# A change to a kernel

A Trainium2 kernel in raw Bass. Each change is traced through the code before it is run; then its result is given, and at the end why.

## The inputs

From the reference program:

~~~python
kernel_name = 'mk_xattn_ffn_d1_seqx_r8_b8fdf1'
~~~

The reference program's inputs, by name, type and shape:

~~~text
x: float32 [64, 64, 128]
ctx_1024: float32 [64, 64, 128]
L0_xattn_Wq: float32 [128, 128]
L0_xattn_bq: float32 [128]
L0_xattn_Wkv: float32 [256, 128]
L0_xattn_bkv: float32 [256]
L0_xattn_q_gamma: float32 [8]
L0_xattn_k_gamma: float32 [8]
L0_ffn_w1: float32 [128, 512]
L0_ffn_b1: float32 [512]
L0_ffn_w2: float32 [512, 128]
L0_ffn_b2: float32 [128]
~~~

## The kernel

This version passes the check below. Parts that the changes do not touch are left out, as marked.

~~~python
from contextlib import ExitStack
import concourse.bass as bass
from concourse import mybir
F32 = mybir.dt.float32
F16 = mybir.dt.float16
I32 = mybir.dt.int32
ALU = mybir.AluOpType
ACT = mybir.ActivationFunctionType
AX = mybir.AxisListType
P = 128
BATCH, SEQ, DIM = 64, 64, 128
TOKENS = BATCH * SEQ
HEADS, DH = 16, 8
FF = 512
TILES = TOKENS // P
STEPS = TILES // 2
PAIRS = HEADS // 2
ROWS = 32
KT = HEADS * ROWS // P
VW = 16
GT = 4
GROUPS = TILES // GT
GTOK = GT * P
CH = FF // P
UNITS = 2
UW = CH // UNITS * GTOK
LN_EPS = 1e-5
RMS_EPS = 1.1920928955078125e-07
FIX = 256.0
ROUND = 12582912.0
SEG = 64
def xattn_ffn(nc, x_d, ctx_d, wq_d, bq_d, wkv_d, bkv_d, gq_d, gk_d, w1_d, b1_d, w2_d, b2_d, out_d):
# ... lines 33 to 37 left out
    def runs(n, count):
        return not isinstance(n, int) or 0 <= n < count
    ctx = ExitStack()
    with ctx:
        def sb(name, shape, dt=F32):
            return ctx.enter_context(nc.sbuf_tensor(name, shape, dt))
        def ps(name, shape, dt=F32):
            return ctx.enter_context(nc.psum_tensor(name, shape, dt))
        ident = sb("ident", [P, P])
        ident16 = sb("ident16", [P, P], F16)
        ones16 = sb("ones16", [P, P], F16)
        ln_eps = sb("ln_eps", [P, GT])
        minus_half = sb("minus_half", [P, GT])
        rms_eps = sb("rms_eps", [P, 1])
        round_c = sb("round_c", [P, 1])
        round_out = sb("round_out", [P, 1])
        gelu_lo = sb("gelu_lo", [P, 1])
# ... lines 55 to 67 left out
        B_Q, B_K, B_1, B_2, B_END = 0, DIM, 2 * DIM, 2 * DIM + FF, 3 * DIM + FF
        b_rows = sb("b_rows", [3, B_END])
# ... lines 70 to 74 left out
        x_all = sb("x_all", [P, TOKENS])
        c_in = [sb(f"c_in{k}", [P, 2, DIM]) for k in range(2)]
        stats = sb("stats", [P, GT, 6])
        moments = sb("moments", [P, GT, 2])
        var_eps = sb("var_eps", [P, GT])
        rstd = sb("rstd", [P, GT])
        xn = sb("xn", [P, 2, DIM])
        xcT = sb("xcT", [P, 2, 2, P])
        qk_sq = sb("qk_sq", [P, 2, 2, DIM])
        ms = sb("ms", [P, 4 * HEADS])
# ... lines 85 to 88 left out
        partsT = [sb(f"partsT{t}", [P, 2, KT, P], F16) for t in range(2)]
# ... lines 90 to 94 left out
        xn2 = sb("xn2", [P, GT, DIM])
# ... lines 96 to 98 left out
        frac = [sb(f"frac{u}", [P, UW], I32) for u in range(UNITS)]
        g_lo = [sb(f"g_lo{u}", [P, UW]) for u in range(UNITS)]
        g_hi = [sb(f"g_hi{u}", [P, UW]) for u in range(UNITS)]
        rise = [sb(f"rise{u}", [P, UW]) for u in range(UNITS)]
        act_q = [sb(f"act_q{u}", [P, UW // GTOK, GTOK]) for u in range(UNITS)]
        ffr = sb("ffr", [P, GTOK])
# ... lines 105 to 107 left out
        bank_qkT = ps("bank_qkT", [P, 1024], F16)
        bank_o = ps("bank_o", [P, 512])
        banks_s = [ps(f"banks_s{t}", [P, 1024]) for t in range(2)]
        def bank_s(i):
            return banks_s[i // 2][:, 512 * (i % 2):512 * (i % 2 + 1)]
        names = """w_loaded identity_set identity_ready consts_set consts_ready blocks_zeroed blocks_set
            w_transposed w_ready setup_dve setup_done
            x_loaded c_loaded c_free ln_stats ln_moments ln_var ln_rstd xn_centred xn_ready
            in_t in_t_copied qk_proj qk_squared ms_ready ms_logged rms_ready qk_normed q_scaled
            hi_ready hi2_ready lo_ready parts_t parts_t_copied scores_ready probs_ready v_proj v_evac
            pv_done outT_copied out_back den_ready attn_ready x1_ready
            f_stats f_moments f_var f_rstd xn2_centred xn2_ready x2_t x2_t_copied h_proj hz_ready
            seg_ready frac_ready glo_ready ghi_ready rise_ready slope_done gelu_done actq_ready
            ff_proj ffr_ready y_ready y_stored""".split()
        S = {n: ctx.enter_context(nc.semaphore(n)) for n in names}
        def wait(eng, name, value):
            if not isinstance(value, int) or value > 0:
                eng.wait_ge(S[name], value)
        def wait_alone(eng, name, value):
            wait(eng, name, value)
            if not isinstance(value, int):
                eng.nop(nofuse=True)
        block = ctx.enter_context(nc.Block())
        def tok(step_or_group, tile, tiles_per):
            return bass.ds((step_or_group * tiles_per + tile) * P, P)
        W_LOADS = 13
        SETUP_DVE = 15
        LOOP_FROM, LOOP_TO = 2, STEPS - 4
        F_FROM, F_TO = 2, GROUPS - 3
        @block.sync
        def _(sp):
            def load_x(s):
                wait(sp, "x_loaded", s * 16)
                sp.dma_start(x_all[:, bass.ds(s * 2 * P, 2 * P)].rearrange("p (t d) -> p t d", t=2),
                             x_tok[:, bass.ds(s * 2, 2), :]).then_inc(S["x_loaded"], 16)
            def load_c(s, par):
                wait(sp, "c_loaded", s * 16)
                wait(sp, "c_free", s * 16 if not isinstance(s, int) or s > 1 else 0)
                sp.dma_start(c_in[par][:], c_tok[:, bass.ds(s * 2, 2), :]).then_inc(S["c_loaded"], 16)
            load_x(0)
            load_c(0, 0)
            load_x(1)
            load_c(1, 1)
            load_x(2)
            load_x(3)
            with sp.Fori(1, STEPS // 2 - 1) as j:
                load_c(2 * j, 0)
                load_x(2 * j + 2)
                load_c(2 * j + 1, 1)
                load_x(2 * j + 3)
            load_c(STEPS - 2, 0)
            load_c(STEPS - 1, 1)
            with sp.Fori(0, GROUPS) as g:
                sp.wait_ge(S["y_ready"], g + 1)
                sp.dma_start(out_tok[:, bass.ds(g * GT, GT), :], y_out[:].rearrange("p (t d) -> p t d", t=GT)).then_inc(S["y_stored"], 16)
            sp.wait_ge(S["y_stored"], 16 * GROUPS)
        @block.gpsimd
        def _(pool):
            g = nc.gpsimd
            g.memset(ident[:], 0.0).then_inc(S["identity_set"], 1)
            pool.wait_ge(S["identity_set"], 1)
            g.affine_select(out=ident[:], in_=ident[:], compare_op=ALU.not_equal, fill=1.0, base=0,
                            pattern=[[-1, P]], channel_multiplier=1).then_inc(S["identity_ready"], 1)
            g.memset(ln_eps[:], LN_EPS).then_inc(S["consts_set"], 1)
            g.memset(minus_half[:], -0.5).then_inc(S["consts_set"], 1)
            pool.wait_ge(S["consts_set"], 2)
            def layer_norm(out, x_cols, n, sems, count):
                var_done, rstd_done, centred, done = (S[name] for name in sems)
                g.tensor_tensor(var_eps[:, 0:n], moments[:, 0:n, 1], ln_eps[:, 0:n], ALU.add).then_inc(var_done, 1)
                g.tensor_tensor(out, x_all[:, x_cols].rearrange("p (t d) -> p t d", t=n),
                                moments[:, 0:n, 0:1].to_broadcast([P, n, DIM]), ALU.subtract).then_inc(centred, 1)
                pool.wait_ge(var_done, count)
                g.tensor_tensor(rstd[:, 0:n], var_eps[:, 0:n], minus_half[:, 0:n], ALU.pow).then_inc(rstd_done, 1)
                pool.wait_ge(centred, count)
                pool.wait_ge(rstd_done, count)
                g.tensor_tensor(out, out, rstd[:, 0:n].unsqueeze(2).to_broadcast([P, n, DIM]), ALU.mult).then_inc(done, 1)
            def norm_x(s):
                wait(pool, "ln_moments", 2 * s + 2)
                wait(pool, "in_t", s)
                layer_norm(xn[:], bass.ds(s * 2 * P, 2 * P), 2, ("ln_var", "ln_rstd", "xn_centred", "xn_ready"), s + 1)
            def scale_q(s):
                wait(pool, "qk_normed", s + 1)
                q = qk_hat[:, :, 0, :].rearrange("p t (h d) -> p t h d", d=DH)
                g.tensor_tensor(q, q, gqk[:, :].unsqueeze(1).unsqueeze(1).to_broadcast([P, 2, HEADS, DH]),
                                ALU.mult).then_inc(S["q_scaled"], 1)
            def lows(s):
                wait(pool, "hi_ready", s + 1)
                wait(pool, "parts_t", 2 * s)
                for which, slot in ((0, 1), (1, 2)):
                    g.tensor_tensor(parts[:, :, which, :, slot, :],
                                    qk_hat[:, :, which, :].rearrange("p t (h d) -> p t h d", d=DH),
                                    parts[:, :, which, :, 0, :], ALU.subtract).then_inc(S["lo_ready"], 1)
            def residual(s):
                wait(pool, "attn_ready", 2 * (s + 1))
                xs = x_all[:, bass.ds(s * 2 * P, 2 * P)]
                g.tensor_tensor(xs, xs, attn[:], ALU.add).then_inc(S["x1_ready"], 1)
            def step(s):
                if runs(s + 1, STEPS):
                    scale_q(s + 1)
                if runs(s + 1, STEPS):
                    lows(s + 1)
                if runs(s + 3, STEPS):
                    norm_x(s + 3)
                if runs(s - 1, STEPS):
                    residual(s - 1)
            step(-3)
            g.tensor_copy(ident16[:], ident[:]).then_inc(S["consts_ready"], 1)
            g.memset(ones16[:], 1.0).then_inc(S["consts_ready"], 1)
            g.memset(b_parts[:], 0.0).then_inc(S["blocks_zeroed"], 1)
            g.memset(parts[:, :, :, :, :, :].rearrange("p t q h s d -> p (t q h s d)"), 0.0).then_inc(S["blocks_zeroed"], 1)
            for k in range(2):
                g.memset(v_blk[k][:, :, :, :, :].rearrange("p b q h e -> p (b q h e)"), 0.0).then_inc(S["blocks_zeroed"], 1)
            pool.wait_ge(S["blocks_zeroed"], 4)
            for k in range(2):
                for half in range(2):
                    wait(pool, "blocks_set", 2 * k + half)
                    g.memset(v_blk[k][64 * half:64 * half + 64, :, :, half, DH:DH + 1].rearrange("p b q e -> p b (q e)"), 1.0).then_inc(S["blocks_set"], 1)
            pool.wait_ge(S["blocks_set"], 4)
            step(-2)
            pool.wait_ge(S["setup_done"], 1)
            for s in range(-1, LOOP_FROM):
                step(s)
# ... lines 230 to 233 left out
                step(s)
            def f_norm(gr):
                wait(pool, "f_moments", GT * (gr + 1))
                wait(pool, "x2_t", gr)
                layer_norm(xn2[:], bass.ds(gr * GTOK, GTOK), GT, ("f_var", "f_rstd", "xn2_centred", "xn2_ready"), gr + 1)
            def f_rise(gr, u):
                n = UNITS * gr + u
                wait(pool, "ghi_ready", n + 1)
                wait(pool, "glo_ready", n + 1)
                wait(pool, "actq_ready", n - 1)
                g.tensor_tensor(rise[u][:], g_hi[u][:], g_lo[u][:], ALU.subtract).then_inc(S["rise_ready"], 1)
            def group(gr):
                for u in range(UNITS):
                    if runs(gr, GROUPS):
                        f_rise(gr, u)
                if runs(gr + 3, GROUPS):
                    f_norm(gr + 3)
            for gr in range(-3, F_FROM):
                group(gr)
            with pool.Fori(F_FROM, F_TO) as gr:
                group(gr)
            for gr in range(F_TO, GROUPS):
                group(gr)
        @block.scalar
        def _(act):
# ... lines 259 to 269 left out
            def copy_in(s):
                wait(act, "in_t", s + 1)
                wait(act, "v_proj", s)
                a.activation(xcT[:].rearrange("p a t n -> p (a t n)"), bank_in[:], ACT.Copy).then_inc(S["in_t_copied"], 1)
            def square(s):
                wait(act, "qk_proj", s + 1)
                wait(act, "ms_ready", s)
                a.activation(qk_sq[:].rearrange("p t q d -> p (t q d)"), bank_qk[:], ACT.Square).then_inc(S["qk_squared"], 1)
            def rms(s):
                wait(act, "ms_ready", s + 1)
                a.activation(ms_ln[:], ms[:], ACT.Ln, bias=rms_eps[:], scale=1.0 / DH).then_inc(S["ms_logged"], 1)
                wait(act, "ms_logged", s + 1)
                wait(act, "qk_normed", s)
                a.activation(rms_inv[:], ms_ln[:], ACT.Exp, scale=-0.5).then_inc(S["rms_ready"], 1)
            def copy_parts(s, t):
                wait(act, "parts_t", 2 * s + t + 1)
                wait(act, "scores_ready", 4 * s)
                a.activation(partsT[t][:].rearrange("p q k n -> p (q k n)"), bank_qkT[:], ACT.Copy).then_inc(S["parts_t_copied"], 1)
            def copy_outT(s):
                wait(act, "pv_done", s + 1)
                wait(act, "out_back", s)
                a.activation(outT[:].rearrange("p t g n -> p (t g n)"), bank_o[:], ACT.Copy).then_inc(S["outT_copied"], 1)
            def exps(s, i):
                wait(act, "scores_ready", 4 * s + i + 1)
                wait(act, "pv_done", s)
                a.activation(probs[i][:].rearrange("p t g n -> p (t g n)"), bank_s(i), ACT.Exp).then_inc(S["probs_ready"], 1)
            def step(s):
                if runs(s, STEPS):
                    copy_parts(s, 0)
                    copy_parts(s, 1)
                if runs(s - 1, STEPS):
                    copy_outT(s - 1)
                if runs(s + 2, STEPS):
                    copy_in(s + 2)
                if runs(s, STEPS):
                    exps(s, 0)
                    exps(s, 1)
                if runs(s + 2, STEPS):
                    square(s + 2)
                if runs(s, STEPS):
                    exps(s, 2)
                    exps(s, 3)
                if runs(s + 2, STEPS):
                    rms(s + 2)
            act.wait_ge(S["setup_dve"], 5)
            for s in range(-2, LOOP_FROM):
                step(s)
# ... lines 317 to 322 left out
            def copy_x2(gr):
                wait(act, "x2_t", gr + 1)
                wait(act, "h_proj", UNITS * gr)
                a.activation(x2T[:], bank_in[:], ACT.Copy).then_inc(S["x2_t_copied"], 1)
            def round_hidden(gr, u):
                n = UNITS * gr + u
                wait(act, "h_proj", n + 1)
                wait(act, "frac_ready", n - 1)
                a.activation(hz[u][:], banks_s[u][:], ACT.Identity, bias=round_c[:]).then_inc(S["hz_ready"], 1)
            def gelu(gr, u):
                n = UNITS * gr + u
                wait(act, "seg_ready", n + 1)
                wait(act, "gelu_done", n - 1)
                wait(act, "rise_ready", n - 1)
                a.activation(g_lo[u][:], seg0[u][:], ACT.Gelu, bias=gelu_lo[:], scale=1.0 / FIX).then_inc(S["glo_ready"], 1)
                a.activation(g_hi[u][:], seg0[u][:], ACT.Gelu, bias=gelu_hi[:], scale=1.0 / FIX).then_inc(S["ghi_ready"], 1)
            def round_out_ff(gr):
                wait(act, "ff_proj", gr + 1)
                wait(act, "y_ready", gr)
                a.activation(ffr[:], bank_o[:], ACT.Identity, bias=round_out[:], scale=1.0 / FIX).then_inc(S["ffr_ready"], 1)
            def group(gr):
                if runs(gr, GROUPS):
                    gelu(gr, 0)
                if runs(gr + 2, GROUPS):
                    copy_x2(gr + 2)
                if runs(gr + 1, GROUPS):
                    round_hidden(gr + 1, 0)
                if runs(gr, GROUPS):
                    gelu(gr, 1)
                if runs(gr + 1, GROUPS):
                    round_hidden(gr + 1, 1)
                if runs(gr - 1, GROUPS):
                    round_out_ff(gr - 1)
            for gr in range(-2, F_FROM):
                group(gr)
            with act.Fori(F_FROM, F_TO) as gr:
                group(gr)
# ... lines 360 to 362 left out
        def _(dve):
# ... lines 364 to 367 left out
            def ln_statistics(s):
                wait(dve, "x_loaded", (s + 1) * 16)
                for t in range(2):
                    v.bn_stats(stats[:, t, :], x_all[:, tok(s, t, 2)]).then_inc(S["ln_stats"], 1)
            def ln_aggregate(s):
                wait(dve, "xn_ready", s)
                wait_alone(dve, "ln_stats", 2 * s + 2)
                for t in range(2):
                    v.bn_aggr(moments[:, t, :], stats[:, t, :]).then_inc(S["ln_moments"], 1)
            def mean_square(s):
                wait(dve, "qk_squared", s + 1)
                wait(dve, "ms_logged", s)
                v.tensor_reduce(ms[:], qk_sq[:].rearrange("p t q (h d) -> p (t q h) d", d=DH), AX.X, ALU.add).then_inc(S["ms_ready"], 1)
# ... lines 381 to 387 left out
            def highs(s):
                wait(dve, "q_scaled", s + 1)
                wait(dve, "parts_t", 2 * s)
                hat = qk_hat[:].rearrange("p t q (h d) -> p (t q) h d", d=DH)
                v.tensor_copy(parts[:, :, :, :, 0, :].rearrange("p t q h d -> p (t q) h d"), hat).then_inc(S["hi_ready"], 1)
                for which, slot in ((0, 2), (1, 1)):
                    v.tensor_copy(parts[:, :, which, :, slot, :],
                                  qk_hat[:, :, which, :].rearrange("p t (h d) -> p t h d", d=DH)).then_inc(S["hi2_ready"], 1)
            def bias_v(s, par):
                wait(dve, "v_proj", s + 1)
                wait(dve, "pv_done", s - 1)
                for half in range(2):
                    rows = slice(64 * half, 64 * half + 64)
                    v.tensor_tensor(v_blk[par][rows, :, :, half, 0:DH],
                                    bank_in[rows, 0:4 * 64].rearrange("p (b q d) -> p b q d", b=4, d=DH),
                                    bv_rep[rows, :, :, :].rearrange("p i g d -> p (i g) d").unsqueeze(1).to_broadcast([64, 4, PAIRS, DH]),
                                    ALU.add).then_inc(S["v_evac"], 1)
            def heads_out(s):
                wait(dve, "out_back", s + 1)
                wait(dve, "x1_ready", s)
                o = bank_o[:].rearrange("p (a i h e) -> p a i h e", i=4, h=2, e=VW)
                v.reciprocal(den_inv[:], bank_o[:].rearrange("p (c e) -> p c e", e=VW)[:, :, DH]).then_inc(S["den_ready"], 1)
                wait(dve, "den_ready", s + 1)
                for half in range(2):
                    v.tensor_tensor(attn[:].rearrange("p (a h i d) -> p a h i d", h=2, i=4, d=DH)[:, :, half],
                                    o[:, :, :, half, 0:DH],
                                    den_inv[:].rearrange("p (a i h) -> p a i h", i=4, h=2)[:, :, :, half].unsqueeze(3).to_broadcast([P, 4, 4, DH]),
                                    ALU.mult).then_inc(S["attn_ready"], 1)
            def step(s, par):
                if runs(s + 1, STEPS):
                    normalise(s + 1)
                if runs(s + 3, STEPS):
                    ln_statistics(s + 3)
                if runs(s + 1, STEPS):
                    highs(s + 1)
                    bias_v(s + 1, 1 - par)
                if runs(s + 3, STEPS):
                    ln_aggregate(s + 3)
                if runs(s - 1, STEPS):
                    heads_out(s - 1)
                if runs(s + 2, STEPS):
                    mean_square(s + 2)
            step(-3, 1)
            dve.wait_ge(S["w_loaded"], 16 * 10)
            dve.wait_ge(S["identity_ready"], 1)
            kv = bkv_rep[:].rearrange("p (h d e) -> p h d e", d=DH, e=2)
            done = 5
            def setup(instruction, then=True):
                nonlocal done
                instruction.then_inc(S["setup_dve"], 1)
                done += 1
                if then:
                    dve.wait_ge(S["setup_dve"], done)
            setup(v.tensor_tensor(gqk[:], gq_rep[:], gk_rep[:], ALU.mult))
            v.tensor_scalar(gqk[:], gqk[:], float(DH) ** -0.5, None, ALU.mult).then_inc(S["setup_done"], 1)
            for half in range(2):
                rows = slice(64 * half, 64 * half + 64)
                for gg in range(2):
                    h0 = 8 * gg + 4 * half
                    setup(v.tensor_copy(bv_rep[rows, :, gg, :], kv[rows, h0:h0 + 4, :, 1]), then=False)
            v.tensor_scalar(w1[:], w1[:], FIX, None, ALU.mult).then_inc(S["setup_done"], 1)
            setup(v.tensor_copy(b_rows[:, B_K:B_1].rearrange("p (h d) -> p h d", d=DH), kv[0:3, :, :, 0]), then=False)
            setup(v.tensor_scalar(b_rows[:, B_1:B_END], b_rows[:, B_1:B_END], FIX, None, ALU.mult))
            setup(v.tensor_copy(b_hi[:], b_rows[:]))
            setup(v.tensor_tensor(b_rest[:], b_rows[:], b_hi[:], ALU.subtract))
            setup(v.tensor_copy(b_mid[:], b_rest[:]))
# ... lines 454 to 470 left out
            for s in range(LOOP_TO, STEPS + 1):
                step(s, s % 2)
            def f_statistics(gr):
                wait(dve, "f_moments", GT * gr)
                wait(dve, "x1_ready", GT // 2 * (gr + 1))
                for t in range(GT):
                    v.bn_stats(stats[:, t, :], x_all[:, tok(gr, t, GT)]).then_inc(S["f_stats"], 1)
            def f_aggregate(gr):
                wait(dve, "xn2_ready", gr)
                wait_alone(dve, "f_stats", GT * (gr + 1))
                for t in range(GT):
                    v.bn_aggr(moments[:, t, :], stats[:, t, :]).then_inc(S["f_moments"], 1)
            def f_segments(gr, u):
                n = UNITS * gr + u
                wait(dve, "hz_ready", n + 1)
                wait(dve, "ghi_ready", n - 1)
                v.tensor_scalar(seg0[u][:].bitcast(I32), hz[u][:].bitcast(I32), -SEG, None, ALU.bitwise_and).then_inc(S["seg_ready"], 1)
                v.tensor_scalar(frac[u][:], hz[u][:].bitcast(I32), SEG - 1, None, ALU.bitwise_and).then_inc(S["frac_ready"], 1)
            def f_slope(gr, u):
                n = UNITS * gr + u
                wait(dve, "rise_ready", n + 1)
                wait(dve, "frac_ready", n + 1)
                v.scalar_tensor_tensor(rise[u][:], rise[u][:], FIX / SEG, frac[u][:], ALU.mult, ALU.mult).then_inc(S["slope_done"], 1)
            def f_interpolate(gr, u):
                n = UNITS * gr + u
                wait(dve, "slope_done", n + 1)
                v.scalar_tensor_tensor(rise[u][:], g_lo[u][:], FIX, rise[u][:], ALU.mult, ALU.add).then_inc(S["gelu_done"], 1)
            def f_round(gr, u):
                n = UNITS * gr + u
                wait(dve, "gelu_done", n + 1)
                wait(dve, "ff_proj", gr)
                v.tensor_scalar(act_q[u][:].rearrange("p c n -> p (c n)"), rise[u][:], ROUND, ROUND, ALU.add, ALU.subtract).then_inc(S["actq_ready"], 1)
            def f_out(gr):
                wait(dve, "ffr_ready", gr + 1)
                wait(dve, "y_stored", 16 * gr)
                v.scalar_tensor_tensor(y_out[:], ffr[:], ROUND / FIX, x_all[:, bass.ds(gr * GTOK, GTOK)],
                                       ALU.subtract, ALU.add).then_inc(S["y_ready"], 1)
            def group(gr):
                for u in range(UNITS):
                    if runs(gr - 1, GROUPS):
                        f_slope(gr - 1, u)
                    if u == 0 and runs(gr + 3, GROUPS):
                        f_statistics(gr + 3)
                    if u == 1 and runs(gr - 2, GROUPS):
                        f_out(gr - 2)
                    if runs(gr - 1, GROUPS):
                        f_interpolate(gr - 1, u)
                    if runs(gr, GROUPS):
                        f_segments(gr, u)
                    if runs(gr - 1, GROUPS):
                        f_round(gr - 1, u)
                    if u == 0 and runs(gr + 3, GROUPS):
                        f_aggregate(gr + 3)
            for gr in range(-3, F_FROM):
                group(gr)
            with dve.Fori(F_FROM, F_TO) as gr:
                group(gr)
# ... lines 528 to 530 left out
        def _(pe):
# ... lines 532 to 538 left out
            def bias(out, b0, stop=False):
                t_.matmul(out, ones16[:], b_parts[:, b0:b0 + DIM], start=True, stop=stop)
            def transpose_in(s, par):
                wait(pe, "c_loaded", (s + 1) * 16)
                wait(pe, "v_evac", 2 * s)
                for t in range(2):
                    last = t_.transpose(bank_in[:, P * (2 + t):P * (3 + t)], c_in[par][:, t, :], ident[:])
                last.then_inc(S["c_free"], 32 if isinstance(s, int) and s == 0 else 16)
                wait(pe, "xn_ready", s + 1)
                for t in range(2):
                    last = t_.transpose(bank_in[:, P * t:P * t + P], xn[:, t, :], ident[:])
                last.then_inc(S["in_t"], 1)
# ... lines 551 to 560 left out
            def project_v(s):
                wait(pe, "in_t_copied", s + 1)
                for half in range(2):
                    w = wvT[:, half, :, :, :].rearrange("p i g d -> p (i g d)")
                    for b in range(4):
                        last = t_.matmul(bank_in[64 * half:64 * half + 64, 64 * b:64 * b + 64],
                                         xcT[:, 1, b // 2, 64 * (b % 2):64 * (b % 2) + 64], w, start=True, stop=True)
                last.then_inc(S["v_proj"], 1)
            def transpose_parts(s, t):
                if t == 0:
                    wait(pe, "hi_ready", s + 1)
                    wait(pe, "hi2_ready", 2 * s + 2)
                    wait(pe, "lo_ready", 2 * s + 2)
                wait(pe, "parts_t_copied", 2 * s + t)
                for which in range(2):
                    rows = parts[:, t, which, :, :, :].rearrange("p h s d -> p (h s d)")
                    for k in range(KT):
                        c0 = (which * KT + k) * P
                        last = t_.transpose(bank_qkT[:, c0:c0 + P], rows[:, P * k:P * k + P], ident16[:])
                last.then_inc(S["parts_t"], 1)
            def scores(s, i):
                if i == 0:
                    wait(pe, "parts_t_copied", 2 * s + 2)
                wait(pe, "probs_ready", 4 * s + i - 3)
                rg = slice(ROWS * i, ROWS * i + ROWS)
                for t in range(2):
                    for k in range(KT):
                        half, gg = k % 2, k // 2
                        for b in range(2):
                            cols, c0 = slice(64 * b, 64 * b + 64), (2 * t + gg) * P + 64 * b
                            last = t_.matmul(bank_s(i)[64 * half:64 * half + 64, c0:c0 + 64],
                                             partsT[t][rg, 1, k, cols], partsT[t][rg, 0, k, cols],
                                             start=True, stop=True, tile_position=(ROWS * i, 64 * half))
                last.then_inc(S["scores_ready"], 1)
            def times_v(s, t, par):
                if t == 0:
                    wait(pe, "probs_ready", 4 * s + 4)
                    wait(pe, "v_evac", 2 * s + 2)
                    wait(pe, "attn_ready", 2 * s)
                for gg in range(2):
                    for b in range(2):
                        for i in range(4):
                            c0 = (2 * t + gg) * P + 64 * b
                            last = t_.matmul(bank_o[ROWS * i:ROWS * i + ROWS, c0:c0 + 64],
                                             v_blk[par][:, 2 * t + b, 2 * i + gg, :, :].rearrange("p h e -> p (h e)"),
                                             probs[i][:, t, gg, 64 * b:64 * b + 64],
                                             start=True, stop=True, tile_position=(0, ROWS * i))
                if t == 1:
                    last.then_inc(S["pv_done"], 1)
            def out_back(s):
                wait(pe, "outT_copied", s + 1)
                for a in range(4):
                    last = t_.transpose(bank_o[:, P * a:P * a + P], outT[:, a // 2, a % 2, :], ident[:])
                last.then_inc(S["out_back"], 1)
            def step(s, par):
                if runs(s, STEPS):
                    transpose_parts(s, 0)
                if runs(s - 1, STEPS):
                    times_v(s - 1, 0, 1 - par)
                if runs(s, STEPS):
                    transpose_parts(s, 1)
                if runs(s - 1, STEPS):
                    times_v(s - 1, 1, 1 - par)
                if runs(s + 2, STEPS):
                    transpose_in(s + 2, par)
                if runs(s, STEPS):
                    scores(s, 0)
                    scores(s, 1)
                if runs(s - 1, STEPS):
                    out_back(s - 1)
                if runs(s + 2, STEPS):
                    project_qk(s + 2)
                if runs(s, STEPS):
                    scores(s, 2)
                    scores(s, 3)
                if runs(s + 2, STEPS):
                    project_v(s + 2)
            pe.wait_ge(S["w_ready"], 7)
            pe.wait_ge(S["consts_ready"], 2)
            pe.wait_ge(S["setup_done"], 3)
# ... lines 641 to 647 left out
            for s in range(LOOP_TO, STEPS + 1):
                step(s, s % 2)
            def transpose_x2(gr):
                wait(pe, "xn2_ready", gr + 1)
                wait(pe, "x2_t_copied", gr)
                for t in range(GT):
                    last = t_.transpose(bank_in[:, P * t:P * t + P], xn2[:, t, :], ident[:])
                last.then_inc(S["x2_t"], 1)
            def hidden(gr, u):
                n = UNITS * gr + u
# ... lines 658 to 666 left out
            def down(gr):
                wait(pe, "ffr_ready", gr)
                for t in range(GT):
                    out = bank_o[:, DIM * t:DIM * t + DIM]
                    bias(out, B_2)
                    if t == 0:
                        wait(pe, "actq_ready", UNITS * (gr + 1))
                    for c in range(CH):
                        last = t_.matmul(out, act_q[c // 2][:, c % 2, P * t:P * t + P], w2[:, c, :],
                                         start=False, stop=(c == CH - 1))
                last.then_inc(S["ff_proj"], 1)
            def group(gr):
                if runs(gr + 1, GROUPS):
                    hidden(gr + 1, 0)
                    hidden(gr + 1, 1)
                if runs(gr + 2, GROUPS):
                    transpose_x2(gr + 2)
                if runs(gr - 1, GROUPS):
                    down(gr - 1)
# ... lines 686 to 693 left out
_INS = ['x', 'ctx_1024', 'L0_xattn_Wq', 'L0_xattn_bq', 'L0_xattn_Wkv', 'L0_xattn_bkv', 'L0_xattn_q_gamma',
        'L0_xattn_k_gamma', 'L0_ffn_w1', 'L0_ffn_b1', 'L0_ffn_w2', 'L0_ffn_b2']
_OUTS = [((BATCH, SEQ, DIM), 'float32')]
def kernel(**inputs):
# ... lines 698 to 703 left out
    for name in _INS:
        a = _np.ascontiguousarray(inputs[name])
        arrays[f"in_{name}_dram"] = a
        args.append(nc.dram_tensor(f"in_{name}_dram", a.shape, _mybir.dt.from_np(a.dtype), kind="ExternalInput").ap())
    for i, (shape, dtype) in enumerate(_OUTS):
        dt = _mybir.dt.from_np(_np.dtype(dtype))
        args.append(nc.dram_tensor(f"out_{i}_dram", shape, dt, kind="ExternalOutput").ap())
# ... lines 711 to 714 left out
~~~

## The check

Each version is built for the chip and then run in the instruction-level simulator with its race detector on. The run must end, and the outputs must be finite and agree with the reference within bounds. A version can fail by a data race, a semaphore race, a deadlock, NaN or inf, wrong values, a read of memory that it has not written, or a refusal by the build. The simulator fills memory that was never written with NaN and refuses most reads of bytes that still belong to an earlier tile.

## Change 1, to the kernel above

~~~diff
--- before.py
+++ after.py
@@ -48,6 +48,7 @@
         ones16 = sb("ones16", [P, P], F16)
         ln_eps = sb("ln_eps", [P, GT])
         minus_half = sb("minus_half", [P, GT])
+        minus_one = sb("minus_one", [P, GT])
         rms_eps = sb("rms_eps", [P, 1])
         round_c = sb("round_c", [P, 1])
         round_out = sb("round_out", [P, 1])
@@ -78,6 +79,8 @@
         moments = sb("moments", [P, GT, 2])
         var_eps = sb("var_eps", [P, GT])
         rstd = sb("rstd", [P, GT])
+        minus_mean = sb("minus_mean", [P, GT])
+        shift = sb("shift", [P, GT])
         xn = sb("xn", [P, 2, DIM])
         xcT = sb("xcT", [P, 2, 2, P])
         qk_sq = sb("qk_sq", [P, 2, 2, DIM])
@@ -114,10 +117,10 @@
             w_transposed w_ready setup_dve setup_done
             x_loaded c_loaded c_free ln_stats ln_moments ln_var ln_rstd xn_centred xn_ready
             in_t in_t_copied qk_proj qk_squared ms_ready ms_logged rms_ready qk_normed q_scaled
-            hi_ready hi2_ready lo_ready parts_t parts_t_copied scores_ready probs_ready v_proj v_evac
+            hi_ready hi2_ready lo_ready parts_t parts_t_copied0 parts_t_copied1 scores_ready probs_ready v_proj v_evac
             pv_done outT_copied out_back den_ready attn_ready x1_ready
-            f_stats f_moments f_var f_rstd xn2_centred xn2_ready x2_t x2_t_copied h_proj hz_ready
-            seg_ready frac_ready glo_ready ghi_ready rise_ready slope_done gelu_done actq_ready
+            f_stats f_moments f_var f_neg f_rstd f_shift xn2_ready x2_t x2_t_copied h_proj hz_ready
+            seg_ready frac_ready glo_ready ghi_ready rise_ready slope0_done slope1_done gelu0_done gelu1_done actq0_ready actq1_ready
             ff_proj ffr_ready y_ready y_stored""".split()
         S = {n: ctx.enter_context(nc.semaphore(n)) for n in names}
         def wait(eng, name, value):
@@ -133,7 +136,7 @@
         W_LOADS = 13
         SETUP_DVE = 15
         LOOP_FROM, LOOP_TO = 2, STEPS - 4
-        F_FROM, F_TO = 2, GROUPS - 3
+        F_FROM, F_TO = 2, GROUPS - 4
         @block.sync
         def _(sp):
             def load_x(s):
@@ -170,7 +173,8 @@
                             pattern=[[-1, P]], channel_multiplier=1).then_inc(S["identity_ready"], 1)
             g.memset(ln_eps[:], LN_EPS).then_inc(S["consts_set"], 1)
             g.memset(minus_half[:], -0.5).then_inc(S["consts_set"], 1)
-            pool.wait_ge(S["consts_set"], 2)
+            g.memset(minus_one[:], -1.0).then_inc(S["consts_set"], 1)
+            pool.wait_ge(S["consts_set"], 3)
             def layer_norm(out, x_cols, n, sems, count):
                 var_done, rstd_done, centred, done = (S[name] for name in sems)
                 g.tensor_tensor(var_eps[:, 0:n], moments[:, 0:n, 1], ln_eps[:, 0:n], ALU.add).then_inc(var_done, 1)
@@ -202,15 +206,14 @@
                 xs = x_all[:, bass.ds(s * 2 * P, 2 * P)]
                 g.tensor_tensor(xs, xs, attn[:], ALU.add).then_inc(S["x1_ready"], 1)
             def step(s):
+                if runs(s + 2, STEPS):
+                    norm_x(s + 2)
                 if runs(s + 1, STEPS):
                     scale_q(s + 1)
-                if runs(s + 1, STEPS):
                     lows(s + 1)
-                if runs(s + 3, STEPS):
-                    norm_x(s + 3)
                 if runs(s - 1, STEPS):
                     residual(s - 1)
-            step(-3)
+            step(-2)
             g.tensor_copy(ident16[:], ident[:]).then_inc(S["consts_ready"], 1)
             g.memset(ones16[:], 1.0).then_inc(S["consts_ready"], 1)
             g.memset(b_parts[:], 0.0).then_inc(S["blocks_zeroed"], 1)
@@ -223,7 +226,6 @@
                     wait(pool, "blocks_set", 2 * k + half)
                     g.memset(v_blk[k][64 * half:64 * half + 64, :, :, half, DH:DH + 1].rearrange("p b q e -> p b (q e)"), 1.0).then_inc(S["blocks_set"], 1)
             pool.wait_ge(S["blocks_set"], 4)
-            step(-2)
             pool.wait_ge(S["setup_done"], 1)
             for s in range(-1, LOOP_FROM):
                 step(s)
@@ -234,25 +236,36 @@
                 step(s)
             def f_norm(gr):
                 wait(pool, "f_moments", GT * (gr + 1))
-                wait(pool, "x2_t", gr)
-                layer_norm(xn2[:], bass.ds(gr * GTOK, GTOK), GT, ("f_var", "f_rstd", "xn2_centred", "xn2_ready"), gr + 1)
+                wait(pool, "xn2_ready", GT * gr)
+                g.tensor_tensor(var_eps[:], moments[:, :, 1], ln_eps[:], ALU.add).then_inc(S["f_var"], 1)
+                g.tensor_tensor(minus_mean[:], moments[:, :, 0], minus_one[:], ALU.mult).then_inc(S["f_neg"], 1)
+                pool.wait_ge(S["f_var"], gr + 1)
+                g.tensor_tensor(rstd[:], var_eps[:], minus_half[:], ALU.pow).then_inc(S["f_rstd"], 1)
+                pool.wait_ge(S["f_neg"], gr + 1)
+                pool.wait_ge(S["f_rstd"], gr + 1)
+                g.tensor_tensor(shift[:], minus_mean[:], rstd[:], ALU.mult).then_inc(S["f_shift"], 1)
             def f_rise(gr, u):
                 n = UNITS * gr + u
                 wait(pool, "ghi_ready", n + 1)
                 wait(pool, "glo_ready", n + 1)
-                wait(pool, "actq_ready", n - 1)
+                wait(pool, ("actq0_ready", "actq1_ready")[u], gr)
                 g.tensor_tensor(rise[u][:], g_hi[u][:], g_lo[u][:], ALU.subtract).then_inc(S["rise_ready"], 1)
+            def f_interpolate1(gr):
+                wait(pool, "slope1_done", gr + 1)
+                g.tensor_tensor(rise[1][:], g_lo[1][:], rise[1][:], ALU.add).then_inc(S["gelu1_done"], 1)
             def group(gr):
-                for u in range(UNITS):
-                    if runs(gr, GROUPS):
-                        f_rise(gr, u)
                 if runs(gr + 3, GROUPS):
                     f_norm(gr + 3)
+                if runs(gr - 1, GROUPS):
+                    f_interpolate1(gr - 1)
+                if runs(gr, GROUPS):
+                    f_rise(gr, 0)
+                    f_rise(gr, 1)
             for gr in range(-3, F_FROM):
                 group(gr)
             with pool.Fori(F_FROM, F_TO) as gr:
                 group(gr)
-            for gr in range(F_TO, GROUPS):
+            for gr in range(F_TO, GROUPS + 1):
                 group(gr)
         @block.scalar
         def _(act):
@@ -281,10 +294,10 @@
                 wait(act, "ms_logged", s + 1)
                 wait(act, "qk_normed", s)
                 a.activation(rms_inv[:], ms_ln[:], ACT.Exp, scale=-0.5).then_inc(S["rms_ready"], 1)
-            def copy_parts(s, t):
-                wait(act, "parts_t", 2 * s + t + 1)
+            def copy_parts(s):
+                wait(act, "parts_t", 2 * s + 1)
                 wait(act, "scores_ready", 4 * s)
-                a.activation(partsT[t][:].rearrange("p q k n -> p (q k n)"), bank_qkT[:], ACT.Copy).then_inc(S["parts_t_copied"], 1)
+                a.activation(partsT[0][:].rearrange("p q k n -> p (q k n)"), bank_qkT[:], ACT.Copy).then_inc(S["parts_t_copied0"], 1)
             def copy_outT(s):
                 wait(act, "pv_done", s + 1)
                 wait(act, "out_back", s)
@@ -294,23 +307,22 @@
                 wait(act, "pv_done", s)
                 a.activation(probs[i][:].rearrange("p t g n -> p (t g n)"), bank_s(i), ACT.Exp).then_inc(S["probs_ready"], 1)
             def step(s):
+                if runs(s + 1, STEPS):
+                    square(s + 1)
                 if runs(s, STEPS):
-                    copy_parts(s, 0)
-                    copy_parts(s, 1)
+                    copy_parts(s)
+                if runs(s + 1, STEPS):
+                    rms(s + 1)
                 if runs(s - 1, STEPS):
                     copy_outT(s - 1)
-                if runs(s + 2, STEPS):
-                    copy_in(s + 2)
                 if runs(s, STEPS):
                     exps(s, 0)
                     exps(s, 1)
                 if runs(s + 2, STEPS):
-                    square(s + 2)
+                    copy_in(s + 2)
                 if runs(s, STEPS):
                     exps(s, 2)
                     exps(s, 3)
-                if runs(s + 2, STEPS):
-                    rms(s + 2)
             act.wait_ge(S["setup_dve"], 5)
             for s in range(-2, LOOP_FROM):
                 step(s)
@@ -324,6 +336,12 @@
                 wait(act, "x2_t", gr + 1)
                 wait(act, "h_proj", UNITS * gr)
                 a.activation(x2T[:], bank_in[:], ACT.Copy).then_inc(S["x2_t_copied"], 1)
+            def norm_x2(gr):
+                wait(act, "f_shift", gr + 1)
+                wait(act, "x2_t", gr)
+                for t in range(GT):
+                    a.activation(xn2[:, t, :], x_all[:, tok(gr, t, GT)], ACT.Identity,
+                                 bias=shift[:, t:t + 1], scale=rstd[:, t:t + 1]).then_inc(S["xn2_ready"], 1)
             def round_hidden(gr, u):
                 n = UNITS * gr + u
                 wait(act, "h_proj", n + 1)
@@ -332,28 +350,27 @@
             def gelu(gr, u):
                 n = UNITS * gr + u
                 wait(act, "seg_ready", n + 1)
-                wait(act, "gelu_done", n - 1)
+                wait(act, ("gelu0_done", "gelu1_done")[u], gr)
                 wait(act, "rise_ready", n - 1)
                 a.activation(g_lo[u][:], seg0[u][:], ACT.Gelu, bias=gelu_lo[:], scale=1.0 / FIX).then_inc(S["glo_ready"], 1)
                 a.activation(g_hi[u][:], seg0[u][:], ACT.Gelu, bias=gelu_hi[:], scale=1.0 / FIX).then_inc(S["ghi_ready"], 1)
             def round_out_ff(gr):
                 wait(act, "ff_proj", gr + 1)
                 wait(act, "y_ready", gr)
-                a.activation(ffr[:], bank_o[:], ACT.Identity, bias=round_out[:], scale=1.0 / FIX).then_inc(S["ffr_ready"], 1)
+                a.activation(ffr[:], bank_o[:], ACT.Identity, bias=round_out[:]).then_inc(S["ffr_ready"], 1)
             def group(gr):
                 if runs(gr, GROUPS):
+                    round_hidden(gr, 0)
+                    round_hidden(gr, 1)
                     gelu(gr, 0)
+                    gelu(gr, 1)
                 if runs(gr + 2, GROUPS):
                     copy_x2(gr + 2)
-                if runs(gr + 1, GROUPS):
-                    round_hidden(gr + 1, 0)
-                if runs(gr, GROUPS):
-                    gelu(gr, 1)
-                if runs(gr + 1, GROUPS):
-                    round_hidden(gr + 1, 1)
+                if runs(gr + 3, GROUPS):
+                    norm_x2(gr + 3)
                 if runs(gr - 1, GROUPS):
                     round_out_ff(gr - 1)
-            for gr in range(-2, F_FROM):
+            for gr in range(-3, F_FROM):
                 group(gr)
             with act.Fori(F_FROM, F_TO) as gr:
                 group(gr)
@@ -393,6 +410,10 @@
                 for which, slot in ((0, 2), (1, 1)):
                     v.tensor_copy(parts[:, :, which, :, slot, :],
                                   qk_hat[:, :, which, :].rearrange("p t (h d) -> p t h d", d=DH)).then_inc(S["hi2_ready"], 1)
+            def copy_parts(s):
+                wait(dve, "parts_t", 2 * s + 2)
+                wait(dve, "scores_ready", 4 * s)
+                v.tensor_copy(partsT[1][:].rearrange("p q k n -> p (q k n)"), bank_qkT[:]).then_inc(S["parts_t_copied1"], 1)
             def bias_v(s, par):
                 wait(dve, "v_proj", s + 1)
                 wait(dve, "pv_done", s - 1)
@@ -415,18 +436,18 @@
                                     ALU.mult).then_inc(S["attn_ready"], 1)
             def step(s, par):
                 if runs(s + 1, STEPS):
+                    mean_square(s + 1)
                     normalise(s + 1)
+                if runs(s, STEPS):
+                    copy_parts(s)
+                if runs(s + 1, STEPS):
+                    bias_v(s + 1, 1 - par)
+                    highs(s + 1)
+                if runs(s - 1, STEPS):
+                    heads_out(s - 1)
                 if runs(s + 3, STEPS):
                     ln_statistics(s + 3)
-                if runs(s + 1, STEPS):
-                    highs(s + 1)
-                    bias_v(s + 1, 1 - par)
-                if runs(s + 3, STEPS):
                     ln_aggregate(s + 3)
-                if runs(s - 1, STEPS):
-                    heads_out(s - 1)
-                if runs(s + 2, STEPS):
-                    mean_square(s + 2)
             step(-3, 1)
             dve.wait_ge(S["w_loaded"], 16 * 10)
             dve.wait_ge(S["identity_ready"], 1)
@@ -447,7 +468,7 @@
                     setup(v.tensor_copy(bv_rep[rows, :, gg, :], kv[rows, h0:h0 + 4, :, 1]), then=False)
             v.tensor_scalar(w1[:], w1[:], FIX, None, ALU.mult).then_inc(S["setup_done"], 1)
             setup(v.tensor_copy(b_rows[:, B_K:B_1].rearrange("p (h d) -> p h d", d=DH), kv[0:3, :, :, 0]), then=False)
-            setup(v.tensor_scalar(b_rows[:, B_1:B_END], b_rows[:, B_1:B_END], FIX, None, ALU.mult))
+            setup(v.tensor_scalar(b_rows[:, B_1:B_2], b_rows[:, B_1:B_2], FIX, None, ALU.mult))
             setup(v.tensor_copy(b_hi[:], b_rows[:]))
             setup(v.tensor_tensor(b_rest[:], b_rows[:], b_hi[:], ALU.subtract))
             setup(v.tensor_copy(b_mid[:], b_rest[:]))
@@ -476,7 +497,7 @@
                 for t in range(GT):
                     v.bn_stats(stats[:, t, :], x_all[:, tok(gr, t, GT)]).then_inc(S["f_stats"], 1)
             def f_aggregate(gr):
-                wait(dve, "xn2_ready", gr)
+                wait(dve, "f_shift", gr)
                 wait_alone(dve, "f_stats", GT * (gr + 1))
                 for t in range(GT):
                     v.bn_aggr(moments[:, t, :], stats[:, t, :]).then_inc(S["f_moments"], 1)
@@ -485,43 +506,43 @@
                 wait(dve, "hz_ready", n + 1)
                 wait(dve, "ghi_ready", n - 1)
                 v.tensor_scalar(seg0[u][:].bitcast(I32), hz[u][:].bitcast(I32), -SEG, None, ALU.bitwise_and).then_inc(S["seg_ready"], 1)
+                if u == 1:
+                    wait(dve, "slope1_done", gr)
                 v.tensor_scalar(frac[u][:], hz[u][:].bitcast(I32), SEG - 1, None, ALU.bitwise_and).then_inc(S["frac_ready"], 1)
             def f_slope(gr, u):
-                n = UNITS * gr + u
-                wait(dve, "rise_ready", n + 1)
-                wait(dve, "frac_ready", n + 1)
-                v.scalar_tensor_tensor(rise[u][:], rise[u][:], FIX / SEG, frac[u][:], ALU.mult, ALU.mult).then_inc(S["slope_done"], 1)
-            def f_interpolate(gr, u):
-                n = UNITS * gr + u
-                wait(dve, "slope_done", n + 1)
-                v.scalar_tensor_tensor(rise[u][:], g_lo[u][:], FIX, rise[u][:], ALU.mult, ALU.add).then_inc(S["gelu_done"], 1)
+                wait(dve, "rise_ready", UNITS * gr + u + 1)
+                wait(dve, "frac_ready", UNITS * gr + u + 1)
+                v.scalar_tensor_tensor(rise[u][:], rise[u][:], 1.0 / SEG, frac[u][:], ALU.mult, ALU.mult).then_inc(S[f"slope{u}_done"], 1)
+            def f_interpolate0(gr):
+                wait(dve, "slope0_done", gr + 1)
+                v.tensor_tensor(rise[0][:], g_lo[0][:], rise[0][:], ALU.add).then_inc(S["gelu0_done"], 1)
             def f_round(gr, u):
-                n = UNITS * gr + u
-                wait(dve, "gelu_done", n + 1)
+                wait(dve, f"gelu{u}_done", gr + 1)
                 wait(dve, "ff_proj", gr)
-                v.tensor_scalar(act_q[u][:].rearrange("p c n -> p (c n)"), rise[u][:], ROUND, ROUND, ALU.add, ALU.subtract).then_inc(S["actq_ready"], 1)
+                v.tensor_scalar(act_q[u][:].rearrange("p c n -> p (c n)"), rise[u][:], ROUND / FIX, ROUND / FIX, ALU.add, ALU.subtract).then_inc(S[f"actq{u}_ready"], 1)
             def f_out(gr):
                 wait(dve, "ffr_ready", gr + 1)
                 wait(dve, "y_stored", 16 * gr)
                 v.scalar_tensor_tensor(y_out[:], ffr[:], ROUND / FIX, x_all[:, bass.ds(gr * GTOK, GTOK)],
                                        ALU.subtract, ALU.add).then_inc(S["y_ready"], 1)
             def group(gr):
-                for u in range(UNITS):
-                    if runs(gr - 1, GROUPS):
-                        f_slope(gr - 1, u)
-                    if u == 0 and runs(gr + 3, GROUPS):
-                        f_statistics(gr + 3)
-                    if u == 1 and runs(gr - 2, GROUPS):
-                        f_out(gr - 2)
-                    if runs(gr - 1, GROUPS):
-                        f_interpolate(gr - 1, u)
-                    if runs(gr, GROUPS):
-                        f_segments(gr, u)
-                    if runs(gr - 1, GROUPS):
-                        f_round(gr - 1, u)
-                    if u == 0 and runs(gr + 3, GROUPS):
-                        f_aggregate(gr + 3)
-            for gr in range(-3, F_FROM):
+                if runs(gr - 1, GROUPS):
+                    f_slope(gr - 1, 1)
+                if runs(gr, GROUPS):
+                    f_segments(gr, 0)
+                    f_segments(gr, 1)
+                if runs(gr - 1, GROUPS):
+                    f_round(gr - 1, 1)
+                if runs(gr - 2, GROUPS):
+                    f_out(gr - 2)
+                if runs(gr + 4, GROUPS):
+                    f_statistics(gr + 4)
+                    f_aggregate(gr + 4)
+                if runs(gr, GROUPS):
+                    f_slope(gr, 0)
+                    f_interpolate0(gr)
+                    f_round(gr, 0)
+            for gr in range(-4, F_FROM):
                 group(gr)
             with dve.Fori(F_FROM, F_TO) as gr:
                 group(gr)
@@ -571,19 +592,22 @@
                     wait(pe, "hi_ready", s + 1)
                     wait(pe, "hi2_ready", 2 * s + 2)
                     wait(pe, "lo_ready", 2 * s + 2)
-                wait(pe, "parts_t_copied", 2 * s + t)
+                if t == 0:
+                    wait(pe, "parts_t_copied1", s)
+                else:
+                    wait(pe, "parts_t_copied0", s + 1)
                 for which in range(2):
                     rows = parts[:, t, which, :, :, :].rearrange("p h s d -> p (h s d)")
                     for k in range(KT):
                         c0 = (which * KT + k) * P
                         last = t_.transpose(bank_qkT[:, c0:c0 + P], rows[:, P * k:P * k + P], ident16[:])
                 last.then_inc(S["parts_t"], 1)
-            def scores(s, i):
-                if i == 0:
-                    wait(pe, "parts_t_copied", 2 * s + 2)
-                wait(pe, "probs_ready", 4 * s + i - 3)
-                rg = slice(ROWS * i, ROWS * i + ROWS)
-                for t in range(2):
+            def scores(s, t):
+                wait(pe, ("parts_t_copied0", "parts_t_copied1")[t], s + 1)
+                for i in range(4):
+                    if t == 0:
+                        wait(pe, "probs_ready", 4 * s + i - 3)
+                    rg = slice(ROWS * i, ROWS * i + ROWS)
                     for k in range(KT):
                         half, gg = k % 2, k // 2
                         for b in range(2):
@@ -591,7 +615,8 @@
                             last = t_.matmul(bank_s(i)[64 * half:64 * half + 64, c0:c0 + 64],
                                              partsT[t][rg, 1, k, cols], partsT[t][rg, 0, k, cols],
                                              start=True, stop=True, tile_position=(ROWS * i, 64 * half))
-                last.then_inc(S["scores_ready"], 1)
+                    if t == 1:
+                        last.then_inc(S["scores_ready"], 1)
             def times_v(s, t, par):
                 if t == 0:
                     wait(pe, "probs_ready", 4 * s + 4)
@@ -617,24 +642,21 @@
                     transpose_parts(s, 0)
                 if runs(s - 1, STEPS):
                     times_v(s - 1, 0, 1 - par)
+                if runs(s + 1, STEPS):
+                    project_v(s + 1)
                 if runs(s, STEPS):
                     transpose_parts(s, 1)
                 if runs(s - 1, STEPS):
                     times_v(s - 1, 1, 1 - par)
-                if runs(s + 2, STEPS):
-                    transpose_in(s + 2, par)
                 if runs(s, STEPS):
                     scores(s, 0)
                     scores(s, 1)
+                if runs(s + 2, STEPS):
+                    transpose_in(s + 2, par)
                 if runs(s - 1, STEPS):
                     out_back(s - 1)
                 if runs(s + 2, STEPS):
                     project_qk(s + 2)
-                if runs(s, STEPS):
-                    scores(s, 2)
-                    scores(s, 3)
-                if runs(s + 2, STEPS):
-                    project_v(s + 2)
             pe.wait_ge(S["w_ready"], 7)
             pe.wait_ge(S["consts_ready"], 2)
             pe.wait_ge(S["setup_done"], 3)
@@ -648,7 +670,7 @@
             for s in range(LOOP_TO, STEPS + 1):
                 step(s, s % 2)
             def transpose_x2(gr):
-                wait(pe, "xn2_ready", gr + 1)
+                wait(pe, "xn2_ready", GT * (gr + 1))
                 wait(pe, "x2_t_copied", gr)
                 for t in range(GT):
                     last = t_.transpose(bank_in[:, P * t:P * t + P], xn2[:, t, :], ident[:])
@@ -670,7 +692,8 @@
                     out = bank_o[:, DIM * t:DIM * t + DIM]
                     bias(out, B_2)
                     if t == 0:
-                        wait(pe, "actq_ready", UNITS * (gr + 1))
+                        wait(pe, "actq0_ready", gr + 1)
+                        wait(pe, "actq1_ready", gr + 1)
                     for c in range(CH):
                         last = t_.matmul(out, act_q[c // 2][:, c % 2, P * t:P * t + P], w2[:, c, :],
                                          start=False, stop=(c == CH - 1))
~~~

### Trace

1. Diff, hunk by hunk.
 - New `minus_one`, `minus_mean`, `shift`, each [P, 4] fp32, 48 bytes per partition in all.
 - Semaphore names: `parts_t_copied`, `slope_done`, `gelu_done`, `actq_ready` split in two; `xn2_centred` gives way to `f_neg`, `f_shift`.
 - `F_TO` becomes GROUPS - 4 = 4; `consts_set` is waited to 3.
 - Pool `step`: `norm_x(s + 2)` first; starts at -2. `f_norm` makes only rstd and shift; `f_interpolate1` is new.
 - Scalar: `copy_parts` only for t=0, `square`/`rms` a step later, `norm_x2` new, `group` reordered, 1/FIX dropped from `round_out_ff`.
 - Vector: `copy_parts` for t=1, reordered `step`/`group`, biases scaled only over B_1:B_2, units of 1 instead of FIX.
 - PE: `scores(s, t)` with i inside, `project_v(s + 1)` moved, waits renamed.

2. Attention prologue: does every wait find its increment?
 - Pool step(-2) runs `norm_x(0)` on `ln_moments` 2, from Vector step(-3). PE's first `transpose_in(0)` uses it.
 - At -1, Scalar runs `square(0)`, `rms(0)`, `copy_in(1)`. Vector runs `mean_square(0)`, `normalise(0)`, `bias_v(0)`, `highs(0)`. PE runs `project_v(0)` on `in_t_copied` 1, then `transpose_in(1)` on `v_evac` 2 and `xn_ready` 2.
 - `bias_v(0)` needs `rms(0)`, which Scalar queues before `copy_in(1)`, so no ring forms. Vector's `ln_aggregate(2)` needs `xn_ready` 2, from pool step(-1)'s first call.

3. Middle step s, as a possible ring.
 - PE `transpose_parts(s,1)` needs `parts_t_copied0` s+1. Scalar gives it after `square(s+1)`, whose `qk_proj` s+2 came in PE step s-1.
 - PE `scores(s,1)` needs `parts_t_copied1` s+1. Vector's copy follows `normalise(s+1)`, fed by `rms(s+1)`, queued before any `exps(s,...)`. That needs nothing later from PE.
 - `bias_v(s+1)` needs `v_proj` s+2 and `pv_done` s; both are in PE step s before `transpose_in(s+2)`, which needs `v_evac` 2s+4.
 - `copy_in(s+2)` sits after two exps; PE has issued both score halves before `transpose_in`. The printed waits leave no ring. normalise and project_qk are partly left out and are not guessed at.
 - At s=15, `project_v(16)` is dropped; at 16, `times_v(15)`, `copy_outT(15)`, `out_back(15)`, `heads_out(15)`, `residual(15)` remain.

4. Are `bank_qkT` and `partsT` shared safely by two readers? `bank_qkT` is 1024 fp16, one 2 KiB bank. PE rewrites it for t=1 after `wait(pe, "parts_t_copied0", s + 1)` and for the next t=0 after `parts_t_copied1` s. Scalar reads at `parts_t` 2s+1, Vector at 2s+2. All accesses alternate. Both copies wait `scores_ready` 4s, so no old score matmul still reads `partsT`. Vector may read fp16 PSUM and write SBUF. Closed.

5. Score banks with t outside. `scores(s,0)` writes half of each bank after `wait(pe, "probs_ready", 4 * s + i - 3)`. For s=1, i=0..3 these are 1..4, exactly exps(0,i). `scores_ready` rises only at t=1, i in order, so exps(s,i) sees both halves. Different i are different row tiles, which the Trainium skill's PSUM page forbids in one bank; each i has its own bank. Nothing accumulates across start=True, so clearing bits does no harm.

6. `xcT` and `bank_in` now live until the next step. `copy_in(s+3)` waits `v_proj` s+3, so project_v(s+2) has read `xcT`. `transpose_in(s+3)` waits `v_evac` 2s+6, after `bias_v(s+2)`. Nothing else writes `bank_in` between. Closed by those waits.

7. FFN norm buffers. `f_norm(gr)` waits `xn2_ready` 4gr, so Scalar has finished with `rstd` and `shift`, and `minus_mean` was consumed before `f_shift`. `f_aggregate(g)` waits `f_shift` g, after both reads of `moments`. `norm_x2` waits `f_shift` and `x2_t` gr before rewriting `xn2`. Arithmetic: rstd*x - mean*rstd, the same value. The [P,1] scale and bias are legal for an ACTIVATE. `x_all` is ready through `x1_ready`, `f_stats`, `f_moments`, `f_shift`. `minus_one` is covered by `consts_set` 3.

8. First trips of the FFN. Vector -4 makes f_moments 4; pool -3 `f_norm(0)`; Scalar -3 `norm_x2(0)`; PE -2 `transpose_x2(0)`; Scalar -2 `copy_x2(0)`. Group 0: `f_aggregate(4)` needs `f_shift` 4 from pool's first call, which needs f_moments 16 (Vector -1) and xn2_ready 12 (Scalar -1). Good.

9. Group gr: is there a ring among gelu, slope and down?
 - Vector begins `f_slope(gr-1,1)` on rise 2gr, from pool group gr-1. Segments follow `round_hidden(gr,*)`, Scalar's first calls.
 - Pool `f_interpolate1(gr-1)` follows slope1; `f_round(gr-1,1)` follows that; PE `down(gr-1)` gets actq0 and actq1 gr; its `ff_proj` gr then frees `f_round(gr,0)`.
 - Scalar `gelu(gr,1)` needs gelu1 gr from pool's second call. `f_rise(gr,0)` needs gelu(gr,0), and Vector's `f_slope(gr,0)` waits that without holding Scalar.
 - `f_out(gr-2)` needs ffr gr-1 from Scalar group gr-1. No ring. For hidden, the waits are partly left out.

10. Is frac[1] overwritten under `f_slope(gr-1,1)`? `wait(dve, "slope1_done", gr)` precedes that write. frac[0] is safe because `f_round(gr-1,0)` waited for gelu0, which waited for slope0. rise[1]: `f_rise(gr,1)` waits actq1 gr. g_lo[1]: gelu waits gelu1 gr. Each split semaphore has one producing engine, so no wait can be met by a foreign increment.

11. Values. ROUND/FIX = 49152 lies in [2^15, 2^16), where an fp32 ulp is 2^-8, so adding and subtracting still rounds to 1/256. act_q is now 256 times smaller, B_2 is unscaled, and `round_out_ff` drops 1/FIX: all consistent, by a power of two. `f_out` still subtracts ROUND/FIX.

12. Last trips. Loop groups 2 and 3 reach at most gr+4 = 7. Pool now runs group 8, giving `f_interpolate1(7)`; Vector needs groups 8 and 9, whose range line is left out, but the old `f_out(gr - 2)` needed 9 as well.

13. Forecast: the version should pass. The riskiest new access is Vector's rewrite of frac[1] just behind the slope that reads it, closed by `wait(dve, "slope1_done", gr)`. The residual doubt is in the partly hidden waits.

Verdict before the run: it passes the check (chance of passing: 88 in 100).

### Result

The version passed the check.

## Why change 1 passed

A near version failed with a data race:

~~~text
RaceCondition: Single-core race (core 0)
WRITE(frac1) without proper synchronization with prior op READ(frac1) which is DVE instruction #316, but this WRITE is only synchronized with DVE instructions through #314.
Prior Instruction I-1492 : DVE TensorScalarPtr wait:S[frac_ready]>=2 out=[dt.float32@rise1_set:[[1024, 128], [1, 1024]]] in=[dt.float32@rise1_set:[[1024, 128], [1, 1024]], 0.015625, dt.int32@frac1_set:[[1024, 128], [1, 1024]]] op0=AluOpType.mult reverse0=False op1=AluOpType.mult reverse1=False apply_transpose=False is_tensor_scalar_addr=False is_scalar_tensor_tensor=True is_tensor_tensor_scan=False negate_second_output=False  update:S[slope1_done]++1
[cut]
~~~

From that version to this one:

~~~diff
--- before.py
+++ after.py
@@ -507,4 +507,6 @@
                 wait(dve, "ghi_ready", n - 1)
                 v.tensor_scalar(seg0[u][:].bitcast(I32), hz[u][:].bitcast(I32), -SEG, None, ALU.bitwise_and).then_inc(S["seg_ready"], 1)
+                if u == 1:
+                    wait(dve, "slope1_done", gr)
                 v.tensor_scalar(frac[u][:], hz[u][:].bitcast(I32), SEG - 1, None, ALU.bitwise_and).then_inc(S["frac_ready"], 1)
             def f_slope(gr, u):
~~~

The easiest place to break is `frac[1]`. In group gr the Vector queue runs `f_slope(gr - 1, 1)`, which reads it, and soon after `f_segments(gr, 1)`, which overwrites it. The line that keeps this right is `wait(dve, "slope1_done", gr)`.

The near version differs only by lacking that wait and its `if u == 1:`. Its message names the pair: `WRITE(frac1)` against the read by I-1492. That read waits `frac_ready` >= 2 and raises `slope1_done`, so it is `f_slope(0, 1)`, DVE #316, while the write is synchronized only through #314. The write is likely that of `f_segments(1, 1)`, where the added wait asks for 1.

The deciding rule comes from the message: two instructions on the Vector queue, one of which writes what the other reads, are not taken as ordered without a wait or an explicit drain. The Trainium skill's Vector page measures the like for a read after a write; it does not time this write after a read.

In the passing kernel, `f_interpolate(gr - 1, u)` waited `slope_done` on Vector itself before `f_segments(gr, u)`. The change moves unit 1's addition to Pool, so that wait left the Vector queue, and `f_round(gr - 1, 1)`, with its `gelu1_done` wait, comes after the write, as the old `f_round(gr - 1, u)` did. Unit 0 keeps both waits on Vector, through `f_interpolate0` and `f_round`.

The trace in hindsight. The forecast was right. Step 10 decided it: it asked about `frac[1]` under the slope and closed it with the wait that the near version lacks.

One step is false. Step 6 says "Nothing else writes `bank_in` between", but `project_v(s + 2)` writes columns 0 to 255 of it between `copy_in(s + 2)` and `transpose_in(s + 3)`. That is safe through `wait(pe, "in_t_copied", s + 1)` before it and `bias_v` after it.

Steps 3, 9 and 12 left doubt on normalise, project_qk, hidden and Vector's last groups, whose lines are wholly or partly left out. The pass settles these for the simulator; the chip is not run.

To carry over. When an operation moves to another engine, list the waits it made on its old queue and check which later overwrites there relied on them. Here unit 1's interpolation took with it the only wait on the slope between the slope's read of `frac[1]` and its next write.
